# Gated cross-attention followed by an eight-expert Gelu feed-forward layer

A Trainium2 kernel in raw Bass, and a series of changes to it. Each change is traced through the code, then its result is given.

The kernel normalises `x`, runs cross-attention on the context for 8 batches, and then sums eight Gelu experts over all tokens. Most matmul operands are kept as a high and a low float32r part: for most results in the banks `ps` the scalar engine writes the high part from PSUM and the vector engine subtracts to get the low part. Each compute engine walks the same plan, `FIRST`, then `MIDDLE` in a loop, then `LAST`, and three rotating banks `ps` are guarded by a wait on the low part of the item that last used the bank. The experts' weights arrive in pieces through two slots of `w_stage` and are split into `w1s` and `w2s`, the hidden values pass through `ps_scores` and `h_full`, and results are added from `ps[0]` and `ps[1]` into `acc`. All order between engines comes from explicit semaphore counts, computed mostly by `number` in the attention and from `e` in the expert loop.

## The inputs

The reference program's inputs, by name, type and shape:

~~~text
x: float32 [8, 224, 512]
ctx_1024: float32 [8, 750, 512]
g_xattn: float32 [1]
g_ffn: float32 [1]
L0_xattn_Wq: float32 [512, 512]
L0_xattn_Wk: float32 [512, 512]
L0_xattn_Wv: float32 [512, 512]
L0_xattn_Wo: float32 [512, 512]
L0_xattn_bo: float32 [512]
L0_ffn_gate_w: float32 [8, 512]
L0_ffn_gate_b: float32 [8]
L0_ffn_rms_w: float32 [8]
L0_ffn_w1: float32 [8, 512, 1024]
L0_ffn_b1: float32 [8, 1024]
L0_ffn_w2: float32 [8, 1024, 512]
L0_ffn_b2: float32 [8, 512]
~~~

## The kernel

This version passes the check below. Parts that the changes do not touch are left out, as marked.

~~~python
from contextlib import ExitStack
import concourse.bass as bass
from concourse import mybir
ALU = mybir.AluOpType
ACT = mybir.ActivationFunctionType
F32 = mybir.dt.float32
F32R = mybir.dt.float32r
AX = mybir.AxisListType
P = 128
B, NQ, D = 8, 224, 512
NK = 750
H, DH = 8, 64
G = 4
KC = D // P
QT = NQ // 2
KT = NK // 6
NKT = NK // KT
SK = NK // 3
HALVES = [(0, 376), (376, NK)]
N = B * NQ
NE, HID = 8, 1024
HT = HID // P
TT = N // P
CHUNKS = [(0, 4), (4, 4), (8, 3), (11, 3)]
LN_EPS = 1e-5
RMS_EPS = 1.1920928955078125e-07
TEMPERATURE = 0.5
NORM_EPS = 1e-6
def number(item, b):
    kind, db = item[0], item[1]
    n = b + db
    if kind == "C":
        return n * NKT + (item[2] + 1)
    if kind in ("X", "O", "Y"):
        return n * 2 + (item[2] + 1)
    if kind == "K":
        return n * 8 + (item[2] * 4 + item[3] * 2 + item[4] + 1)
    if kind == "Q":
        return n * 4 + (item[2] * 2 + item[3] + 1)
    if kind == "V":
        return n * 12 + (item[2] * 6 + item[3] + 1)
    if kind == "T":
        return n * 24 + (item[2] * 3 + item[3] + 1)
    if kind == "S" or kind == "R":
        return n * 16 + (item[2] * 2 + item[3] + 1)
    assert kind == "P"
    return n * 8 + (item[2] + 1)
def pair_number(b, pair):
    return b * 4 + (pair + 1)
BANKED = "CXKQVTOY"
FILL = [
# ... lines 52 to 60 left out
def body_plan(first, last):
    plan = []
    for h in range(H):
        fill = [[i for i in f if not (first and i[1] < 0) and not (last and i[1] > 0)] for f in FILL[h]]
        nxt = (0, h + 1) if h < H - 1 else (1, 0)
        if not (last and nxt[0]):
            plan += [("S", *nxt, 0), ("S", *nxt, 1)]
        plan += fill[0]
        if not (last and nxt[0]):
            plan += [("R", *nxt, 0)]
        plan += [("T", 0, h, 0)] + fill[1]
        if not (last and nxt[0]):
            plan += [("R", *nxt, 1)]
        plan += [("T", 0, h, 1)] + fill[2] + [("T", 0, h, 2)] + fill[3] + [("P", 0, h)]
        plan += [("END", 0, h)]
    return plan
HEAD_PLAN = ([("C", 0, t) for t in range(3)] + [("X", 0, 0)] + [("C", 0, t) for t in range(3, 6)] + [("X", 0, 1)]
             + [("K", 0, 0, 0, 0), ("K", 0, 0, 0, 1), ("Q", 0, 0, 0), ("S", 0, 0, 0), ("S", 0, 0, 1),
                ("K", 0, 0, 1, 0), ("R", 0, 0, 0), ("K", 0, 0, 1, 1), ("R", 0, 0, 1), ("Q", 0, 0, 1)]
             + [("V", 0, 0, t) for t in range(6)])
TAIL_PLAN = [("O", 0, 0), ("O", 0, 1), ("Y", 0, 0), ("Y", 0, 1)]
def banks(plan, before):
    def in_turn(items):
        items = [i for i in items if i[0] in BANKED]
        return [((n - len(items)) % 3, i) for n, i in enumerate(items)]
    last = {bank: item for bank, item in in_turn(before)}
    out = {}
    for bank, item in in_turn(plan):
        out[item] = (bank, last.get(bank))
        last[bank] = item
    return out
def shifted(plan, d):
    return [(i[0], i[1] + d, *i[2:]) for i in plan]
def alone(eng, waits_passed):
    eng.sem_inc(waits_passed, 1)
def flamingo_kernel(nc, x, ctx, g_xattn, g_ffn, Wq, Wk, Wv, Wo, bo, gate_w, gate_b, rms_w, w1, b1, w2, b2, out,
                    x2_scratch, xt_scratch):
    FIRST, MIDDLE, LAST = body_plan(True, False), body_plan(False, False), body_plan(False, True)
    bank_of = {
        "head": banks(HEAD_PLAN, []),
        "first": banks(FIRST, HEAD_PLAN),
        "middle": banks(MIDDLE, shifted(MIDDLE, -1)),
        "last": banks(LAST, shifted(MIDDLE, -1)),
        "tail": banks(TAIL_PLAN, LAST),
# ... lines 105 to 107 left out
    with ExitStack() as st:
        def sem(name):
            return st.enter_context(nc.semaphore(name))
        def alloc(stack, name, shape, dt=F32):
            return stack.enter_context(nc.sbuf_tensor(name, shape, dt))
# ... lines 113 to 115 left out
        ps = [st.enter_context(nc.psum_tensor(f"bank{i}", [P, 512], F32)) for i in range(3)]
        ps_scores = [st.enter_context(nc.psum_tensor(f"scores{i}", [P, 4, 256], F32)) for i in range(2)]
        ps_pv = st.enter_context(nc.psum_tensor("pv_bank", [P, 512], F32))
        with ExitStack() as att:
            def a(name, shape, dt=F32):
                return alloc(att, name, shape, dt)
            wk = a("wk", [P, 2, KC, D], F32R)
            wv = a("wv", [P, 2, KC, D], F32R)
# ... lines 124 to 189 left out
        yT_stored = sem("yT_stored")
        xT_loaded = [sem(f"xT_loaded{i}") for i in range(len(CHUNKS))]
        small_loaded, small_psum, small_out = sem("small_loaded"), sem("small_psum"), sem("small_out")
        scale_loaded = sem("scale_loaded")
        stage_loaded = [sem(f"stage_loaded{i}") for i in range(2)]
        piece_hi, piece_split = sem("piece_hi"), sem("piece_split")
        acc_set = sem("acc_set")
        h_psum, h_act, h_split = sem("h_psum"), sem("h_act"), sem("h_split")
        y_psum, y_added = sem("y_psum"), sem("y_added")
        gate_psum, gate_copied, gate_tr, gate_step = sem("gate_psum"), sem("gate_copied"), sem("gate_tr"), sem("gate_step")
        gate_pow, gate_exp = sem("gate_pow"), sem("gate_exp")
        x2_loaded = [sem(f"x2_loaded{i}") for i in range(2)]
        final_step, out_ready = sem("final_step"), sem("out_ready")
        out_stored = [sem(f"out_stored{i}") for i in range(2)]
        passed = {k: sem(f"{k}_waits_passed") for k in ("sp", "act", "dve", "pool")}
        block = st.enter_context(nc.Block())
        def batches(eng, run):
            run("first", FIRST, 0)
            with eng.Fori(1, B - 1) as b:
                run("middle", MIDDLE, b)
            run("last", LAST, B - 1)
        @block.sync
        def _(sp):
            def load_ctx(b, t):
                if isinstance(b, int) and b == 0:
                    if t >= 2:
                        sp.wait_ge(in_psum["C"], t - 1)
                else:
                    sp.wait_ge(in_psum["C"], b * NKT + (t - 1))
                sp.dma_start(ctx_raw[0:KT, t % 2, :], ctx[b, t * KT:(t + 1) * KT, :]).then_inc(ctx_loaded[t % 2], 16)
            def load_w(i, w):
                sp.dma_start(w_raw[:, i], w.rearrange("(c p) n -> p c n", p=P)).then_inc(w_loaded[i], 16)
            def load_x(b, qt):
                sp.dma_start(xa[0:QT, qt, :], x[b, qt * QT:(qt + 1) * QT, :]).then_inc(x_loaded[qt], 16)
            def load_xres(b, qt):
                sp.dma_start(xres[0:QT, qt, :], x[b, qt * QT:(qt + 1) * QT, :]).then_inc(xres_loaded[qt], 16)
            def store_x2(b, qt):
                sp.wait_ge(lo_out["O"], number(("O", 0, qt), b))
                sp.dma_start(x2_scratch[b, qt * QT:(qt + 1) * QT, :], xres[0:QT, qt, :]).then_inc(x2_stored[qt], 16)
            def store_yT(b, qt):
                sp.wait_ge(lo_out["Y"], number(("Y", 0, qt), b))
                for part in range(2):
                    sp.dma_start(xt_scratch[part, :, :, b, qt * QT:(qt + 1) * QT],
                                 yT[:, part].bitcast(F32)).then_inc(yT_stored, 16)
            def load_xres_next(b):
                for qt in range(2):
                    sp.wait_ge(x2_stored[qt], b * 16)
                    sp.wait_ge(ln_out, b * 4 + (qt + 1))
                    load_xres(b, qt)
            sp.dma_start(tanh_g[:, 0:1], g_xattn.partition_broadcast(P)).then_inc(g_loaded, 16)
            sp.dma_start(tanh_g[:, 1:2], g_ffn.partition_broadcast(P)).then_inc(g_loaded, 16)
            load_ctx(0, 0)
            load_ctx(0, 1)
            load_w(0, Wk)
            for qt in range(2):
                load_x(0, qt)
            for t in range(2, NKT):
                load_ctx(0, t)
# ... lines 248 to 251 left out
            def batch(name, plan, b):
                if name == "first":
                    sp.wait_ge(w_hi, 4)
                    sp.wait_ge(w_lo, 4)
                    for qt in range(2):
                        load_xres(b, qt)
                else:
                    store_x2(b - 1, 0)
                    store_x2(b - 1, 1)
                    load_xres_next(b)
                    store_yT(b - 1, 0)
                    store_yT(b - 1, 1)
                if name != "last":
                    for qt in range(2):
                        if name != "first":
                            sp.wait_ge(in_psum["Y"], number(("Y", -1, qt), b))
                        sp.wait_ge(in_psum["X"], number(("X", 0, qt), b))
                        load_x(b + 1, qt)
                    for t in range(NKT):
                        load_ctx(b + 1, t)
            batches(sp, batch)
            def load_piece(e, which, j, n):
                if not (isinstance(n, int) and n < 2):
                    sp.wait_ge(piece_split, n - 1)
                if which == 1:
                    src = w1[e, j * P:(j + 1) * P, :]
                    dst = w_stage[:, j % 2, :]
                else:
                    src = w2[e, 2 * j * P:(2 * j + 2) * P, :].rearrange("(c p) n -> p c n", p=P)
                    dst = w_stage[:, j % 2, :].rearrange("p (c n) -> p c n", c=2)
                sp.dma_start(dst, src).then_inc(stage_loaded[j % 2], 16)
            def load_xT(c):
                t0, nt = CHUNKS[c]
                tokens = slice(t0 * P, (t0 + nt) * P)
                for part in range(2):
                    sp.dma_start(xT[:, part, :, tokens].bitcast(F32),
                                 xt_scratch.rearrange("s p c b q -> s p c (b q)")[part, :, :, tokens]
                                 ).then_inc(xT_loaded[c], 16)
# ... lines 290 to 320 left out
            for t in range(TT):
                if t < 2:
                    sp.wait_ge(small_out, 3)
                else:
                    sp.wait_ge(out_stored[t % 2], 16 * (t // 2))
                sp.dma_start(x2_tile[:, t % 2, :], x2_scratch.rearrange("b q d -> (b q) d")[t * P:(t + 1) * P, :]
# ... lines 327 to 336 left out
        def _(pe):
            def three(bank, parts, first=True, last=True):
                n, total = 0, 3 * len(parts)
                for s, m in parts:
                    for i, j in ((0, 0), (0, 1), (1, 0)):
                        mm = pe.matmul(bank, s[i], m[j], start=first and n == 0, stop=last and n == total - 1)
                        n += 1
                return mm
            def transposes(bank, tile, rows, cols):
                for c in range(KC):
                    t = pe.transpose(bank[:, c * rows:(c + 1) * rows], tile[0:rows, c * cols:(c + 1) * cols],
                                     ident[0:rows, 0:rows])
                return t
            def make(item, b, bank_table):
                kind = item[0]
                n = number(item, b) if kind not in ("END",) else None
                if kind in BANKED:
                    i, before = bank_table[item]
                    bank = ps[i]
                    if before is not None:
                        pe.wait_ge(lo_out[before[0]], number(before, b))
                db = item[1]
                if kind == "C":
# ... lines 360 to 410 left out
                elif kind == "P":
# ... lines 412 to 414 left out
                    pe.wait_ge(lo_out["V"], number(("V", db, g, NKT - 1), b))
                    if not (isinstance(b, int) and b == 0 and h < 2):
                        pe.wait_ge(pv_summed, b * 4 + h // 2)
                    for kt in range(NKT):
# ... lines 419 to 421 left out
                        for s in range(2):
                            last = pe.matmul(ps_pv[:, odd * NQ:(odd + 1) * NQ], v,
                                             probsT[0:KT, s, kt // 2, (kt % 2) * NQ:(kt % 2 + 1) * NQ],
                                             start=kt == 0 and s == 0, stop=kt == NKT - 1 and s == 1)
                elif kind == "O":
                    qt = item[2]
                    pe.wait_ge(att_lo, pair_number(b + db, 3))
                    rows = slice(qt * QT, (qt + 1) * QT)
                    last = three(bank[0:QT, :], [([attT[:, s, c, rows] for s in range(2)],
                                                  [wo[:, s, c, :] for s in range(2)]) for c in range(KC)])
                else:
                    return
                last.then_inc(in_psum[kind], 1)
            pe.wait_ge(consts_set, 3)
            waited_w = set()
            for item in HEAD_PLAN:
                w = {"K": 0, "Q": 1, "V": 2}.get(item[0])
                if w is not None and w not in waited_w:
                    waited_w.add(w)
                    pe.wait_ge(w_lo, w + 1)
                make(item, 0, bank_of["head"])
            pe.wait_ge(w_lo, 4)
            def batch(name, plan, b):
                for item in plan:
                    if item[0] != "R":
                        make_or_skip(item, b, bank_of[name])
            def make_or_skip(item, b, table):
                if item[0] != "END":
                    make(item, b, table)
            batches(pe, batch)
            for item in TAIL_PLAN:
                make(item, B - 1, bank_of["tail"])
            pe.wait_ge(small_loaded, 48)
            pe.wait_ge(consts_set, 4)
# ... lines 456 to 459 left out
                t = pe.transpose(ps[1][:, c * NE:(c + 1) * NE], gate_rows[:, c * P:(c + 1) * P], ident[0:NE, 0:NE])
            t.then_inc(small_psum, 1)
            pe.matmul(ps[2][:, :], ones8, b2_rows, start=True, stop=True).then_inc(small_psum, 1)
            hb = [ps_scores[i // 2][:, 2 * (i % 2):2 * (i % 2) + 2, :].rearrange("p a n -> p (a n)") for i in range(4)]
            def ffn_in(e, c):
                t0, nt = CHUNKS[c]
                pe.wait_ge(piece_split, e * 8 + 4)
                for t in range(HT):
                    k = c * HT + t
                    if k >= 4:
                        pe.wait_ge(h_act, e * (4 * HT) + (k - 3))
                    three(hb[t % 4][:, 0:nt * P],
                          [([w1s[:, s, kc, t * P:(t + 1) * P] for s in range(2)],
                            [xT[:, s, kc, t0 * P:(t0 + nt) * P] for s in range(2)]) for kc in range(KC)]
                          ).then_inc(h_psum, 1)
            def ffn_out(e, c):
                t0, nt = CHUNKS[c]
                for t in range(nt):
                    k = t0 + t
                    if k >= 2:
                        pe.wait_ge(y_added, e * TT + (k - 1))
                    for ht in range(HT):
                        if t == 0:
                            pe.wait_ge(h_split, e * (4 * HT) + (c * HT + ht + 1))
                        if k == 0 and ht % 2 == 0:
                            pe.wait_ge(piece_split, e * 8 + (5 + ht // 2))
                        mm = three(ps[k % 2][:, :], [([hs[:, s, ht, t * P:(t + 1) * P] for s in range(2)],
                                                      [w2s[:, s, ht, :] for s in range(2)])],
                                   first=ht == 0, last=ht == HT - 1)
                    mm.then_inc(y_psum, 1)
            def expert(e, extra=None):
                for c in range(len(CHUNKS)):
                    ffn_in(e, c)
                    ffn_out(e, c)
            for c in range(len(CHUNKS)):
                pe.wait_ge(xT_loaded[c], 32)
            pe.wait_ge(small_out, 3)
            pe.wait_ge(exp_out, 16 * B)
            with pe.Fori(0, NE - 1) as e:
                expert(e)
            e = NE - 1
            for c, (t0, nt) in enumerate(CHUNKS):
                pe.wait_ge(h_act, e * 4 * HT - 3 + c)
                for kc in range(KC):
                    for s in range(2):
                        mm = pe.matmul(hb[c][:, 0:nt * P], gate_st[:, kc, :], xT[:, s, kc, t0 * P:(t0 + nt) * P],
                                       start=kc == 0 and s == 0, stop=kc == KC - 1 and s == 1)
                mm.then_inc(gate_psum, 1)
            pe.wait_ge(y_added, e * TT)
            for c, (t0, nt) in enumerate(CHUNKS):
                pe.wait_ge(gate_copied, c + 1)
                for t in range(nt):
# ... lines 512 to 515 left out
        @block.vector
        def _(dve):
            def split_w(i, w):
                dve.wait_ge(w_hi, i + 1)
                dve.tensor_tensor(w[:, 1], w_raw[:, i], w[:, 0].bitcast(F32), ALU.subtract).then_inc(w_lo, 1)
            def lnorm_stats(which, b, src, slot):
                n = n_ln(which, b, slot % 2)
                dve.bn_stats(stats[0:QT, slot, :], src).then_inc(ln_step, 1)
                dve.wait_ge(ln_step, n * 2 - 1)
                alone(dve, passed["dve"])
                dve.bn_aggr(mean_var[0:QT, slot, :], stats[0:QT, slot, :]).then_inc(ln_step, 1)
                dve.wait_ge(ln_step, n * 2)
                dve.tensor_scalar(rstd[0:QT, slot:slot + 1], mean_var[0:QT, slot, 1:2], LN_EPS, None,
                                  ALU.add).then_inc(ln_var, 1)
            def lnorm_apply(which, b, src, dst, slot):
                dve.wait_ge(ln_rstd, n_ln(which, b, slot % 2))
                dve.tensor_scalar(dst, src, mean_var[0:QT, slot, 0:1], rstd[0:QT, slot:slot + 1],
                                  ALU.subtract, ALU.mult).then_inc(ln_out, 1)
            def load_norm_x(b, qt):
                dve.wait_ge(x_loaded[qt], b * 16 + 16)
                lnorm_stats(0, b, xa[0:QT, qt, :], qt)
                lnorm_apply(0, b, xa[0:QT, qt, :], xa[0:QT, qt, :], qt)
            def sub(out, a_, b_):
                return dve.tensor_tensor(out, a_, b_.bitcast(F32), ALU.subtract)
            def drain(item, b, bank_table):
                kind, db = item[0], item[1]
                if kind in ("R", "END", "P", "S", "O"):
                    return special(item, b, bank_table)
                bank = ps[bank_table[item][0]]
                n = number(item, b)
                dve.wait_ge(hi_out[kind], n)
                if kind == "C":
                    t = item[2]
                    cols = slice(t * KT, (t + 1) * KT)
                    last = sub(ctxT[:, 1, :, cols], bank[:, 0:KC * KT].rearrange("p (c k) -> p c k", c=KC),
                               ctxT[:, 0, :, cols])
                elif kind == "X":
                    cols = slice(item[2] * QT, (item[2] + 1) * QT)
                    last = sub(xnT[:, 1, :, cols], bank[:, 0:KC * QT].rearrange("p (c k) -> p c k", c=KC),
                               xnT[:, 0, :, cols])
                elif kind == "Y":
                    last = sub(yT[:, 1], bank[:, 0:KC * QT].rearrange("p (c k) -> p c k", c=KC), yT[:, 0])
                elif kind == "K":
                    _, _, g, p, half = item
                    keys = slice(*HALVES[half])
                    n = keys.stop - keys.start
                    sub(kst[g][64:128, 2 * p, keys], bank[0:64, 0:n], kst[g][0:64, 2 * p, keys])
                    last = sub(kst[g][0:64, 2 * p + 1, keys], bank[64:128, 0:n], kst[g][64:128, 2 * p + 1, keys])
                elif kind == "Q":
                    _, _, g, p = item
                    for odd in range(2):
                        src = slice(64 * odd, 64 * odd + 64)
                        for to in range(2):
                            last = dve.scalar_tensor_tensor(
                                qst[g][64 * to:64 * to + 64, 1, 2 * p + odd, :], bank[src, 0:NQ], DH ** -0.5,
                                qst[g][src, 0, 2 * p + odd, :].bitcast(F32), ALU.mult, ALU.subtract)
                elif kind == "V":
                    _, _, g, t = item
                    last = sub(vst[g][0:KT, t, :, 1:3, :],
                               bank[0:KT, 0:G * DH].rearrange("p (a s d) -> p a s d", a=2, s=2),
                               vst[g][0:KT, t, :, 0::3, :])
                elif kind == "T":
                    k = item[3]
                    last = sub(probsT[0:KT, 1, k, :], bank[0:KT, 0:2 * NQ], probsT[0:KT, 0, k, :])
                last.then_inc(lo_out[kind], 1)
            def special(item, b, bank_table):
# ... lines 582 to 588 left out
                elif kind == "R":
# ... lines 590 to 592 left out
                    dve.reciprocal(row_inv[0:QT, i:i + 1], row_sum[0:QT, i:i + 1]).then_inc(inv_out, 1)
                elif kind == "P" and item[2] % 2:
                    pair = pair_number(b, item[2] // 2)
                    dve.wait_ge(pv_swapped, pair)
                    if not (isinstance(b, int) and b == 0 and item[2] == 1):
                        dve.wait_ge(att_lo, pair - 1)
                    for odd in range(2):
# ... lines 600 to 614 left out
            for qt in range(2):
                load_norm_x(0, qt)
            todo = [wk, wq, wv, wo]
            k = 0
            for item in HEAD_PLAN:
                if item in (("K", 0, 0, 0, 0), ("Q", 0, 0, 0), ("V", 0, 0, 0)):
                    pass
                if item in (("X", 0, 0), ("X", 0, 1), ("K", 0, 0, 0, 1), ("K", 0, 0, 1, 1)):
                    split_w(k, todo[k])
                    k += 1
                drain(item, 0, bank_of["head"])
            dve.wait_ge(bo_loaded, 16)
            dve.wait_ge(tanh_done, 1)
            dve.tensor_scalar(bo_t[:, :], bo_t[:, :], tanh_g[:, 0:1], None, ALU.mult).then_inc(bo_scaled, 1)
            def split_piece(e, which, j, n):
                dve.wait_ge(stage_loaded[j % 2], e * 64 + (16 * (j // 2 + 1) + 32 * (which - 1)))
                if which == 1:
                    dst = [w1s[:, s, j, :] for s in range(2)]
                else:
                    dst = [w2s[:, s, 2 * j:2 * j + 2, :].rearrange("p c n -> p (c n)") for s in range(2)]
                dve.tensor_copy(dst[0], w_stage[:, j % 2, :]).then_inc(piece_hi, 1)
                dve.wait_ge(piece_hi, n + 1)
                sub(dst[1], w_stage[:, j % 2, :], dst[0]).then_inc(piece_split, 1)
            def batch(name, plan, b):
                for item in plan:
                    drain(item, b, bank_of[name])
                    if item[0] == "END" and item[2] in (3, 4) and name != "last":
                        load_norm_x(b + 1, item[2] - 3)
                    if item[0] == "END" and item[2] >= 4 and name == "last":
                        split_piece(0, 1, item[2] - 4, item[2] - 4)
            batches(dve, batch)
            for item in TAIL_PLAN:
                drain(item, B - 1, bank_of["tail"])
            dve.memset(gate_st[:, :, :].bitcast(F32), 0.0).then_inc(small_out, 1)
            dve.wait_ge(small_psum, 1)
            dve.tensor_copy(b1T[:, :], ps[0][:, 0:NE * HT]).then_inc(small_out, 1)
            dve.wait_ge(small_psum, 2)
            dve.wait_ge(small_out, 1)
            gw = ps[1][:, 0:KC * NE].rearrange("p (c n) -> p c n", c=KC)
            dve.tensor_copy(gate_st[:, :, 0:NE], gw).then_inc(gate_step, 1)
            dve.wait_ge(gate_step, 1)
            dve.wait_ge(acc_set, TT)
            sub(gate_st[:, :, NE:2 * NE], gw, gate_st[:, :, 0:NE]).then_inc(small_out, 1)
            def hidden(e, c, with_w2):
                t0, nt = CHUNKS[c]
                for t in range(HT):
                    k = c * HT + t
                    dve.wait_ge(h_act, e * (4 * HT) + (k + 1))
                    sub(hs[:, 1, t, 0:nt * P], h_full[:, t % 2, 0:nt * P], hs[:, 0, t, 0:nt * P]).then_inc(h_split, 1)
                    if with_w2 and t % 2 == 0:
                        split_piece(e, 2, t // 2, e * 8 + (4 + t // 2))
            def add_up(e, k):
                dve.wait_ge(y_psum, e * TT + (k + 1))
                dve.tensor_tensor(acc[:, k, :], ps[k % 2][:, :], acc[:, k, :], ALU.add).then_inc(y_added, 1)
            with dve.Fori(0, NE - 1) as e:
                for c, (t0, nt) in enumerate(CHUNKS):
                    hidden(e, c, c == 0)
                    for t in range(nt):
                        if c == 3:
                            if t == 0:
                                dve.wait_ge(h_psum, e * (4 * HT) + 4 * HT)
                                split_piece(e + 1, 1, 0, e * 8 + 8)
                                split_piece(e + 1, 1, 1, e * 8 + 9)
                            elif t == 1:
                                split_piece(e + 1, 1, 2, e * 8 + 10)
                                split_piece(e + 1, 1, 3, e * 8 + 11)
                        add_up(e, t0 + t)
            e = NE - 1
            step = [1]
            def chain(ins):
                ins.then_inc(gate_step, 1)
                step[0] += 1
                dve.wait_ge(gate_step, step[0])
# ... lines 688 to 725 left out
        def _(act):
            def copy(dst, src, scale=1.0):
                return act.activation(dst, src, ACT.Copy, scale=scale)
            def hi(item, b, bank_table):
# ... lines 730 to 744 left out
                if kind == "P":
                    if item[2] % 2:
# ... lines 747 to 751 left out
                        copy(att_tmp[64:128, :], ps_pv[0:64, NQ:2 * NQ]).then_inc(pv_swapped, 1)
                    return
                bank = ps[bank_table[item][0]]
                act.wait_ge(in_psum[kind], n)
# ... lines 756 to 767 left out
                elif kind == "Y":
                    if item[2] == 1:
                        act.wait_ge(yT_stored, (b + db) * 64 + 32)
                    elif not (isinstance(b, int) and b + db == 0):
                        act.wait_ge(yT_stored, (b + db) * 64)
                    last = copy(yT[:, 0], bank[:, 0:KC * QT].rearrange("p (c k) -> p c k", c=KC))
# ... lines 774 to 796 left out
            for item in HEAD_PLAN:
                hi(item, 0, bank_of["head"])
                if item in order:
                    i, w = order[item]
                    act.wait_ge(w_loaded[i], 16)
                    copy(w[:, 0], w_raw[:, i]).then_inc(w_hi, 1)
            batches(act, lambda name, plan, b: [hi(item, b, bank_of[name]) for item in plan])
            for item in TAIL_PLAN:
                hi(item, B - 1, bank_of["tail"])
            act.wait_ge(small_psum, 3)
            for t in range(TT):
                copy(acc[:, t, :], ps[2][:, :]).then_inc(acc_set, 1)
            act.wait_ge(small_out, 3)
            hb = [ps_scores[i // 2][:, 2 * (i % 2):2 * (i % 2) + 2, :].rearrange("p a n -> p (a n)") for i in range(4)]
            def gelu(e, c):
                t0, nt = CHUNKS[c]
                for t in range(HT):
                    k = c * HT + t
                    act.wait_ge(h_psum, e * (4 * HT) + (k + 1))
                    if k >= 2:
                        act.wait_ge(h_split, e * (4 * HT) + (k - 1))
                    alone(act, passed["act"])
                    bias = b1T[:, bass.ds(e * HT + t, 1)]
                    act.activation(h_full[:, t % 2, 0:nt * P], hb[t % 4][:, 0:nt * P], ACT.Gelu, bias=bias)
                    act.activation(hs[:, 0, t, 0:nt * P], hb[t % 4][:, 0:nt * P], ACT.Gelu,
                                   bias=bias).then_inc(h_act, 1)
            with act.Fori(0, NE - 1) as e:
                for c in range(len(CHUNKS)):
                    gelu(e, c)
            e = NE - 1
            for c, (t0, nt) in enumerate(CHUNKS):
                act.wait_ge(gate_psum, c + 1)
                act.wait_ge(h_split, e * 4 * HT)
# ... lines 830 to 835 left out
            act.activation(lg_lo[:, :, :], logits[:, :, :], ACT.Exp, scale=1.0 / TEMPERATURE).then_inc(gate_exp, 1)
            for c in range(1, len(CHUNKS)):
                gelu(e, c)
        @block.gpsimd
        def _(pool):
            pool.memset(ident[:, :], 0.0).then_inc(consts_set, 1)
            pool.wait_ge(consts_set, 1)
            pool.affine_select(out=ident[:, :], in_=ident[:, :], compare_op=ALU.not_equal, fill=1.0, base=0,
                               pattern=[[-1, P]], channel_multiplier=1).then_inc(consts_set, 1)
            pool.memset(minus_half[:, :], -0.5).then_inc(consts_set, 1)
            pool.wait_ge(consts_set, 3)
            def inv_sqrt(which, b, slot):
                pool.wait_ge(ln_var, n_ln(which, b, slot % 2))
                pool.tensor_tensor(rstd[0:QT, slot:slot + 1], rstd[0:QT, slot:slot + 1], minus_half[0:QT, 0:1],
                                   ALU.pow).then_inc(ln_rstd, 1)
            def handle(item, b):
                kind, db = item[0], item[1]
                if kind == "R":
                    _, _, h, qt = item
                    i = (h % 2) * 2 + qt
                    pool.wait_ge(inv_out, number(item, b))
                    alone(pool, passed["pool"])
                    pool.tensor_scalar(probs[0:QT, i, :], probs[0:QT, i, :], row_inv[0:QT, i:i + 1], None,
                                       ALU.mult).then_inc(probs_scaled, 1)
                elif kind == "P" and item[2] % 2:
                    pair = item[2] // 2
                    n = pair_number(b, pair)
                    pool.wait_ge(pv_summed, n)
                    if pair == 0 and not (isinstance(b, int) and b == 0):
                        pool.wait_ge(in_psum["O"], b * 2)
                    alone(pool, passed["pool"])
                    pool.tensor_copy(attT[:, 0, pair, :], att_sum[:, :]).then_inc(att_hi, 1)
                    pool.wait_ge(att_hi, n)
                    pool.tensor_tensor(attT[:, 1, pair, :], att_sum[:, :], attT[:, 0, pair, :].bitcast(F32),
                                       ALU.subtract).then_inc(att_lo, 1)
                elif kind == "O":
                    inv_sqrt(1, b + db, 2 + item[2])
            def bias_x(b):
                pool.wait_ge(bo_scaled, 1)
                for qt in range(2):
                    pool.wait_ge(xres_loaded[qt], b * 16 + 16)
                    pool.tensor_tensor(xres[0:QT, qt, :], xres[0:QT, qt, :], bo_t[0:QT, :],
                                       ALU.add).then_inc(xres_biased, 1)
            for qt in range(2):
                inv_sqrt(0, 0, qt)
            for item in HEAD_PLAN:
                handle(item, 0)
            def batch(name, plan, b):
                for item in plan:
                    handle(item, b)
                    if item[0] == "END" and item[2] in (3, 4) and name != "last":
                        inv_sqrt(0, b + 1, item[2] - 3)
                    if item[0] == "END" and item[2] == 2:
                        bias_x(b)
            batches(pool, batch)
            for item in TAIL_PLAN:
                handle(item, B - 1)
            pool.wait_ge(small_loaded, 48)
            pool.memset(ones8, 1.0).then_inc(consts_set, 1)
            pool.wait_ge(gate_step, 7)
            pool.tensor_tensor(gate_small[:, 2, :], gate_small[:, 1, :], minus_half[:, 0:TT],
                               ALU.pow).then_inc(gate_pow, 1)
def n_ln(which, b, qt):
    if which == 0:
        if isinstance(b, int) and b == 0:
            return qt + 1
        return b * 4 + (qt - 1)
    if isinstance(b, int) and b == B - 1:
        return 4 * B - 2 + qt + 1
    return b * 4 + (qt + 5)
_INS = ['x', 'ctx_1024', 'g_xattn', 'g_ffn', 'L0_xattn_Wq', 'L0_xattn_Wk', 'L0_xattn_Wv', 'L0_xattn_Wo',
        'L0_xattn_bo', 'L0_ffn_gate_w', 'L0_ffn_gate_b', 'L0_ffn_rms_w', 'L0_ffn_w1', 'L0_ffn_b1', 'L0_ffn_w2',
        'L0_ffn_b2']
def kernel(**inputs):
# ... lines 910 to 915 left out
    for name in _INS:
        a = _np.ascontiguousarray(inputs[name])
        arrays[f"in_{name}"] = a
        args.append(nc.dram_tensor(f"in_{name}", a.shape, _mybir.dt.from_np(a.dtype), kind="ExternalInput").ap())
    args.append(nc.dram_tensor("out_0", (B, NQ, D), F32, kind="ExternalOutput").ap())
    args.append(nc.dram_tensor("x2_scratch", (B, NQ, D), F32, kind="Internal").ap())
    args.append(nc.dram_tensor("xt_scratch", (2, P, KC, B, NQ), F32, kind="Internal").ap())
    flamingo_kernel(nc, *args)
    r = _run(nc, [arrays], core_ids=[0])
    return r.results[0]["out_0"]
~~~

## The check

Each version is built for the chip and then run in the instruction-level simulator with its race detector on. The run must end, and the outputs must be finite and agree with the reference within bounds. A version can fail by a data race (a PSUM bank conflict among them), a semaphore race, a deadlock, NaN or inf, wrong values, a read of memory that it has not written, or a refusal by the build. The simulator fills memory that was never written with NaN and refuses most reads of bytes that still belong to an earlier tile.

## Change 1, to the kernel above

This one passes the check and is taken as given; a later change starts from it.

~~~diff
--- before.py
+++ after.py
@@ -91,8 +91,6 @@
     return out
 def shifted(plan, d):
     return [(i[0], i[1] + d, *i[2:]) for i in plan]
-def alone(eng, waits_passed):
-    eng.sem_inc(waits_passed, 1)
 def flamingo_kernel(nc, x, ctx, g_xattn, g_ffn, Wq, Wk, Wv, Wo, bo, gate_w, gate_b, rms_w, w1, b1, w2, b2, out,
                     x2_scratch, xt_scratch):
     FIRST, MIDDLE, LAST = body_plan(True, False), body_plan(False, False), body_plan(False, True)
@@ -201,7 +199,6 @@
         x2_loaded = [sem(f"x2_loaded{i}") for i in range(2)]
         final_step, out_ready = sem("final_step"), sem("out_ready")
         out_stored = [sem(f"out_stored{i}") for i in range(2)]
-        passed = {k: sem(f"{k}_waits_passed") for k in ("sp", "act", "dve", "pool")}
         block = st.enter_context(nc.Block())
         def batches(eng, run):
             run("first", FIRST, 0)
@@ -522,7 +519,6 @@
                 n = n_ln(which, b, slot % 2)
                 dve.bn_stats(stats[0:QT, slot, :], src).then_inc(ln_step, 1)
                 dve.wait_ge(ln_step, n * 2 - 1)
-                alone(dve, passed["dve"])
                 dve.bn_aggr(mean_var[0:QT, slot, :], stats[0:QT, slot, :]).then_inc(ln_step, 1)
                 dve.wait_ge(ln_step, n * 2)
                 dve.tensor_scalar(rstd[0:QT, slot:slot + 1], mean_var[0:QT, slot, 1:2], LN_EPS, None,
@@ -626,6 +622,11 @@
             dve.wait_ge(bo_loaded, 16)
             dve.wait_ge(tanh_done, 1)
             dve.tensor_scalar(bo_t[:, :], bo_t[:, :], tanh_g[:, 0:1], None, ALU.mult).then_inc(bo_scaled, 1)
+            def batch(name, plan, b):
+                for item in plan:
+                    drain(item, b, bank_of[name])
+                    if item[0] == "END" and item[2] in (3, 4) and name != "last":
+                        load_norm_x(b + 1, item[2] - 3)
             def split_piece(e, which, j, n):
                 dve.wait_ge(stage_loaded[j % 2], e * 64 + (16 * (j // 2 + 1) + 32 * (which - 1)))
                 if which == 1:
@@ -815,7 +816,6 @@
                     act.wait_ge(h_psum, e * (4 * HT) + (k + 1))
                     if k >= 2:
                         act.wait_ge(h_split, e * (4 * HT) + (k - 1))
-                    alone(act, passed["act"])
                     bias = b1T[:, bass.ds(e * HT + t, 1)]
                     act.activation(h_full[:, t % 2, 0:nt * P], hb[t % 4][:, 0:nt * P], ACT.Gelu, bias=bias)
                     act.activation(hs[:, 0, t, 0:nt * P], hb[t % 4][:, 0:nt * P], ACT.Gelu,
@@ -854,7 +854,6 @@
                     _, _, h, qt = item
                     i = (h % 2) * 2 + qt
                     pool.wait_ge(inv_out, number(item, b))
-                    alone(pool, passed["pool"])
                     pool.tensor_scalar(probs[0:QT, i, :], probs[0:QT, i, :], row_inv[0:QT, i:i + 1], None,
                                        ALU.mult).then_inc(probs_scaled, 1)
                 elif kind == "P" and item[2] % 2:
@@ -863,7 +862,6 @@
                     pool.wait_ge(pv_summed, n)
                     if pair == 0 and not (isinstance(b, int) and b == 0):
                         pool.wait_ge(in_psum["O"], b * 2)
-                    alone(pool, passed["pool"])
                     pool.tensor_copy(attT[:, 0, pair, :], att_sum[:, :]).then_inc(att_hi, 1)
                     pool.wait_ge(att_hi, n)
                     pool.tensor_tensor(attT[:, 1, pair, :], att_sum[:, :], attT[:, 0, pair, :].bitcast(F32),
~~~

## Change 2, on top of change 1

~~~diff
--- before.py
+++ after.py
@@ -490,7 +490,6 @@
                     ffn_out(e, c)
             for c in range(len(CHUNKS)):
                 pe.wait_ge(xT_loaded[c], 32)
-            pe.wait_ge(small_out, 3)
             pe.wait_ge(exp_out, 16 * B)
             with pe.Fori(0, NE - 1) as e:
                 expert(e)
@@ -622,11 +621,6 @@
             dve.wait_ge(bo_loaded, 16)
             dve.wait_ge(tanh_done, 1)
             dve.tensor_scalar(bo_t[:, :], bo_t[:, :], tanh_g[:, 0:1], None, ALU.mult).then_inc(bo_scaled, 1)
-            def batch(name, plan, b):
-                for item in plan:
-                    drain(item, b, bank_of[name])
-                    if item[0] == "END" and item[2] in (3, 4) and name != "last":
-                        load_norm_x(b + 1, item[2] - 3)
             def split_piece(e, which, j, n):
                 dve.wait_ge(stage_loaded[j % 2], e * 64 + (16 * (j // 2 + 1) + 32 * (which - 1)))
                 if which == 1:
~~~

The change removes the tensor engine's wait on `small_out` before the expert loop and deletes the first of the two `batch` definitions in the vector block. Two things are to be checked: whether the reads of `ps[0]` and `ps[1]` into `b1T` and `gate_st` finish before `ffn_out` first writes those banks, and whether the remaining `batch` brings `piece_split` to the count that `ffn_in` awaits.

The vector engine copies `ps[0]` into `b1T` and `ps[1]` into `gate_st`. Three of its instructions raise `small_out`: the memset, the `b1T` copy and the last subtraction, which reads `ps[1]` and is issued after `dve.wait_ge(gate_step, 1)` has confirmed the copy before it. The scalar engine passes `act.wait_ge(small_out, 3)` ahead of its first `gelu`, so `h_act` reaches 1 only after these reads. `hidden` awaits that count before it raises `h_split`, and `ffn_out` awaits `h_split` at 1 ahead of its first matmul into `ps[0]`; `ps[1]` follows at `k` = 1. The banks stay ordered without the removed line.

The deleted `batch` had its name bound again before `batches(dve, batch)`. The definition that remains calls `split_piece` at the `END` of heads 4 to 7 in `LAST`, so `piece_split` reaches 4 for `e` = 0. Each trip then adds four `w2` pieces and, at `c == 3`, four `w1` pieces: 8 per trip, which is what `e * 8 + 4` expects.

Verdict: it passes the check.

Result: the version passed the check.

## Change 3, on top of change 2

~~~diff
--- before.py
+++ after.py
@@ -80,14 +80,19 @@
              + [("V", 0, 0, t) for t in range(6)])
 TAIL_PLAN = [("O", 0, 0), ("O", 0, 1), ("Y", 0, 0), ("Y", 0, 1)]
 def banks(plan, before):
-    def in_turn(items):
-        items = [i for i in items if i[0] in BANKED]
-        return [((n - len(items)) % 3, i) for n, i in enumerate(items)]
-    last = {bank: item for bank, item in in_turn(before)}
+    last = {}
+    n = 0
+    for item in before:
+        if item[0] in BANKED:
+            last[n % 3] = item
+            n += 1
     out = {}
-    for bank, item in in_turn(plan):
-        out[item] = (bank, last.get(bank))
-        last[bank] = item
+    n = 0
+    for item in plan:
+        if item[0] in BANKED:
+            out[item] = (n % 3, last.get(n % 3))
+            last[n % 3] = item
+            n += 1
     return out
 def shifted(plan, d):
     return [(i[0], i[1] + d, *i[2:]) for i in plan]
@@ -463,7 +468,7 @@
                 pe.wait_ge(piece_split, e * 8 + 4)
                 for t in range(HT):
                     k = c * HT + t
-                    if k >= 4:
+                    if not (isinstance(e, int) and e == 0 and k < 4):
                         pe.wait_ge(h_act, e * (4 * HT) + (k - 3))
                     three(hb[t % 4][:, 0:nt * P],
                           [([w1s[:, s, kc, t * P:(t + 1) * P] for s in range(2)],
@@ -473,8 +478,10 @@
                 t0, nt = CHUNKS[c]
                 for t in range(nt):
                     k = t0 + t
-                    if k >= 2:
+                    if not (isinstance(e, int) and e == 0 and k < 2):
                         pe.wait_ge(y_added, e * TT + (k - 1))
+                    else:
+                        pe.wait_ge(small_out, 3)
                     for ht in range(HT):
                         if t == 0:
                             pe.wait_ge(h_split, e * (4 * HT) + (c * HT + ht + 1))
@@ -621,6 +628,11 @@
             dve.wait_ge(bo_loaded, 16)
             dve.wait_ge(tanh_done, 1)
             dve.tensor_scalar(bo_t[:, :], bo_t[:, :], tanh_g[:, 0:1], None, ALU.mult).then_inc(bo_scaled, 1)
+            def batch(name, plan, b):
+                for item in plan:
+                    drain(item, b, bank_of[name])
+                    if item[0] == "END" and item[2] in (3, 4) and name != "last":
+                        load_norm_x(b + 1, item[2] - 3)
             def split_piece(e, which, j, n):
                 dve.wait_ge(stage_loaded[j % 2], e * 64 + (16 * (j // 2 + 1) + 32 * (which - 1)))
                 if which == 1:
@@ -630,16 +642,11 @@
                 dve.tensor_copy(dst[0], w_stage[:, j % 2, :]).then_inc(piece_hi, 1)
                 dve.wait_ge(piece_hi, n + 1)
                 sub(dst[1], w_stage[:, j % 2, :], dst[0]).then_inc(piece_split, 1)
-            def batch(name, plan, b):
-                for item in plan:
-                    drain(item, b, bank_of[name])
-                    if item[0] == "END" and item[2] in (3, 4) and name != "last":
-                        load_norm_x(b + 1, item[2] - 3)
-                    if item[0] == "END" and item[2] >= 4 and name == "last":
-                        split_piece(0, 1, item[2] - 4, item[2] - 4)
             batches(dve, batch)
             for item in TAIL_PLAN:
                 drain(item, B - 1, bank_of["tail"])
+            for j in range(4):
+                split_piece(0, 1, j, j)
             dve.memset(gate_st[:, :, :].bitcast(F32), 0.0).then_inc(small_out, 1)
             dve.wait_ge(small_psum, 1)
             dve.tensor_copy(b1T[:, :], ps[0][:, 0:NE * HT]).then_inc(small_out, 1)
@@ -808,7 +815,7 @@
                 for t in range(HT):
                     k = c * HT + t
                     act.wait_ge(h_psum, e * (4 * HT) + (k + 1))
-                    if k >= 2:
+                    if not (isinstance(e, int) and e == 0 and k < 2):
                         act.wait_ge(h_split, e * (4 * HT) + (k - 1))
                     bias = b1T[:, bass.ds(e * HT + t, 1)]
                     act.activation(h_full[:, t % 2, 0:nt * P], hb[t % 4][:, 0:nt * P], ACT.Gelu, bias=bias)
~~~

The change numbers banks from each plan's start, moves the first `split_piece` calls behind the tail, and makes the conditions of the loop waits in `ffn_in`, `ffn_out` and `gelu` depend on `e`. Two things are to be checked: whether the predecessors in `bank_of["middle"]` are the last users of their banks when `FIRST` precedes, and whether waits such as `e * TT + (k - 1)` have valid targets at `e` = 0.

By `number` a batch has 6 `C`, 2 each of `X`, `O` and `Y`, 8 `K`, 4 `Q`, 12 `V` and 24 `T`: 60 banked items. `TAIL_PLAN` makes the last batch's two `O` and two `Y`, so in the body these four carry −1; `FIRST` drops them and keeps 56. Counted from the start, the last three banked items have indices 57, 58, 59 in `MIDDLE`, banks 0, 1, 2, but 53, 54, 55 in `FIRST`, banks 2, 0, 1.

`bank_of["middle"]` uses `shifted(MIDDLE, -1)`, so the first `MIDDLE` item on `ps[0]` awaits `lo_out` of the third-last item. In `FIRST` that item lay on `ps[2]`, and the second-last was on `ps[0]`. Its scalar-engine copy comes later and may still be reading when the matmul writes. The Trainium skill's page "PSUM — Partial Sum Buffer" states that the hardware does not arbitrate this.

The loop waits stand behind all batches. There `e` is no `int`, and `e * TT + (k - 1)` starts at −1, but the bank clash is met first.

Verdict: it fails with a data race.

Result: the version failed with a data race.

~~~text
PsumBankConflict: PSUM bank conflict (core 0): PE WRITE(bank0) and the earlier Activation READ(bank0) both use PSUM bank 0, partitions 0-31, and nothing orders them: the earlier instruction is Activation instruction #134 and engine PE is only synchronized with Activation instructions through #133. Two engines may not access one 2048-byte PSUM bank within the same 32-partition quadrant at the same time, reads included and whether or not their bytes overlap (here partitions 0-124 on Activation and 0-127 on PE): the bank is one single-ported RAM per partition and the hardware does not arbitrate. On trn2 the NEFF runs to completion and NRT reports TRAINIUM_NC_ERROR_TYPE_PSUM_COLLISION (NRT_EXEC_COMPLETED_WITH_ERR, code 1004), a colliding read can return corrupted data and a colliding Activation or DVE write is mostly dropped; measured for every pairing of a PE write, an Activation read or write and a DVE read or write in one block, clean across quadrants and across banks. Order the two with a semaphore wait, or put them on different banks. (neuron-cc's scheduler fences such pairs, in a pass concourse does not run; Tile serializes the accesses to each PSUM bank.)
[cut]
~~~

## Change 4, to the kernel above

~~~diff
--- before.py
+++ after.py
@@ -216,6 +216,7 @@
                         sp.wait_ge(in_psum["C"], t - 1)
                 else:
                     sp.wait_ge(in_psum["C"], b * NKT + (t - 1))
+                    alone(sp, passed["sp"])
                 sp.dma_start(ctx_raw[0:KT, t % 2, :], ctx[b, t * KT:(t + 1) * KT, :]).then_inc(ctx_loaded[t % 2], 16)
             def load_w(i, w):
                 sp.dma_start(w_raw[:, i], w.rearrange("(c p) n -> p c n", p=P)).then_inc(w_loaded[i], 16)
@@ -225,16 +226,20 @@
                 sp.dma_start(xres[0:QT, qt, :], x[b, qt * QT:(qt + 1) * QT, :]).then_inc(xres_loaded[qt], 16)
             def store_x2(b, qt):
                 sp.wait_ge(lo_out["O"], number(("O", 0, qt), b))
+                alone(sp, passed["sp"])
                 sp.dma_start(x2_scratch[b, qt * QT:(qt + 1) * QT, :], xres[0:QT, qt, :]).then_inc(x2_stored[qt], 16)
             def store_yT(b, qt):
                 sp.wait_ge(lo_out["Y"], number(("Y", 0, qt), b))
+                alone(sp, passed["sp"])
                 for part in range(2):
                     sp.dma_start(xt_scratch[part, :, :, b, qt * QT:(qt + 1) * QT],
                                  yT[:, part].bitcast(F32)).then_inc(yT_stored, 16)
             def load_xres_next(b):
                 for qt in range(2):
                     sp.wait_ge(x2_stored[qt], b * 16)
+                    alone(sp, passed["sp"])
                     sp.wait_ge(ln_out, b * 4 + (qt + 1))
+                    alone(sp, passed["sp"])
                     load_xres(b, qt)
             sp.dma_start(tanh_g[:, 0:1], g_xattn.partition_broadcast(P)).then_inc(g_loaded, 16)
             sp.dma_start(tanh_g[:, 1:2], g_ffn.partition_broadcast(P)).then_inc(g_loaded, 16)
@@ -265,7 +270,9 @@
                     for qt in range(2):
                         if name != "first":
                             sp.wait_ge(in_psum["Y"], number(("Y", -1, qt), b))
+                            alone(sp, passed["sp"])
                         sp.wait_ge(in_psum["X"], number(("X", 0, qt), b))
+                        alone(sp, passed["sp"])
                         load_x(b + 1, qt)
                     for t in range(NKT):
                         load_ctx(b + 1, t)
@@ -273,6 +280,7 @@
             def load_piece(e, which, j, n):
                 if not (isinstance(n, int) and n < 2):
                     sp.wait_ge(piece_split, n - 1)
+                    alone(sp, passed["sp"])
                 if which == 1:
                     src = w1[e, j * P:(j + 1) * P, :]
                     dst = w_stage[:, j % 2, :]
@@ -493,7 +501,6 @@
                     ffn_out(e, c)
             for c in range(len(CHUNKS)):
                 pe.wait_ge(xT_loaded[c], 32)
-            pe.wait_ge(small_out, 3)
             pe.wait_ge(exp_out, 16 * B)
             with pe.Fori(0, NE - 1) as e:
                 expert(e)
@@ -522,7 +529,6 @@
                 n = n_ln(which, b, slot % 2)
                 dve.bn_stats(stats[0:QT, slot, :], src).then_inc(ln_step, 1)
                 dve.wait_ge(ln_step, n * 2 - 1)
-                alone(dve, passed["dve"])
                 dve.bn_aggr(mean_var[0:QT, slot, :], stats[0:QT, slot, :]).then_inc(ln_step, 1)
                 dve.wait_ge(ln_step, n * 2)
                 dve.tensor_scalar(rstd[0:QT, slot:slot + 1], mean_var[0:QT, slot, 1:2], LN_EPS, None,
~~~

The change adds `alone` calls after several waits on the sync engine, and removes the one in `lnorm_stats` and the tensor engine's wait on `small_out`. Two things are to be checked: whether the waits in front of the sync engine's DMAs and of `bn_aggr` hold with `alone` added or removed, and whether the vector engine's reads of `ps[0]` and `ps[1]` precede the first matmul of `ffn_out`.

Each added line, `alone(sp, passed["sp"])`, executes `eng.sem_inc(waits_passed, 1)`: one increment and no wait. It stands behind a wait and ahead of the DMA, as between `sp.wait_ge(piece_split, n - 1)` and the load into `w_stage`. Semaphore waits are passed on the issuing sequencer before a DMA is dispatched, so each DMA is still held by the same count. For `w_stage`, `n - 1` splits mean that piece `n - 2`, the slot's earlier content, has been read. On the vector engine `dve.wait_ge(ln_step, n * 2 - 1)` is now directly ahead of `bn_aggr`, and `bn_stats` brings `ln_step` to that number.

The reads of `ps[0]` into `b1T` and of `ps[1]` into `gate_st` end before `small_out` is 3. The scalar engine passes `act.wait_ge(small_out, 3)` before `gelu` raises `h_act`; `hidden` awaits `h_act` before it raises `h_split`; and `ffn_out` awaits `h_split` at 1 before its first matmul. That chain keeps both reads ahead of the matmul.

Verdict: it passes the check.

Result: the version passed the check.
